# A change to a kernel

A Trainium2 kernel in raw Bass. Each change is traced through the code before it is run; then its result is given, and at the end why.

## The inputs

From the reference program:

~~~python
kernel_name = 'mk_macaron_d2_jaxref_r8_332c07'
~~~

The reference program's inputs, by name, type and shape:

~~~text
L0_attn_x: float32 [4, 1024, 128]
L0_attn_w_qkv: float32 [3072, 128]
L0_attn_w_out: float32 [128, 1024]
L0_attn_b_out: float32 [128]
L0_ffn_ln1_weight: float32 [128]
L0_ffn_ln1_bias: float32 [128]
L0_ffn_ln2_weight: float32 [128]
L0_ffn_ln2_bias: float32 [128]
L0_ffn_qkv_weight: float32 [192, 128]
L0_ffn_proj_weight: float32 [128, 128]
L0_ffn_router_weight: float32 [8, 128]
L0_ffn_moe_w1: float32 [8, 128, 256]
L0_ffn_moe_w2: float32 [8, 256, 128]
L1_attn_A: float32 [32, 32]
L1_attn_Bm: float32 [32, 128]
L1_attn_C: float32 [128, 32]
L1_attn_D: float32 [128, 128]
L1_attn_ln_w: float32 [128]
L1_attn_ln_b: float32 [128]
L1_attn_W1: float32 [512, 128]
L1_attn_b1: float32 [512]
L1_attn_W2: float32 [128, 512]
L1_attn_b2: float32 [128]
L1_ffn_w1: float32 [512, 128]
L1_ffn_b1: float32 [512]
L1_ffn_w2: float32 [128, 512]
L1_ffn_b2: float32 [128]
~~~

## The kernel

This version passes the check below. Parts that the changes do not touch are left out, as marked.

~~~python
import concourse.bass as bass
from concourse import mybir
from contextlib import ExitStack
F32 = mybir.dt.float32
F16 = mybir.dt.float16
U32 = mybir.dt.uint32
ALU = mybir.AluOpType
ACT = mybir.ActivationFunctionType
AX = mybir.AxisListType
NB, SEQ, D = 4, 1024, 128
GROUPS = SEQ // 128
EPS = 1e-5
MASKED = -1e30
ONE = 1
# ... lines 15 to 21 left out
FC = 4
STATE = 32
def causal_moe_ffn(nc, S, tag, s_weights, weights_loaded):
# ... lines 25 to 28 left out
    with ExitStack() as ctx:
# ... lines 30 to 34 left out
        def sem(name):
            sems.append(ctx.enter_context(nc.semaphore(f"{tag}_{name}")))
# ... lines 37 to 50 left out
        after = sb("after", [128, NB, D])
# ... lines 52 to 73 left out
        def grp(t, g):
            return t[:, bass.ds(g, 1), :, :].rearrange("p a s d -> p (a s) d")
        with nc.Block() as block:
            @block.sync
            def _(sp):
# ... lines 79 to 81 left out
            def _(pool):
# ... lines 83 to 123 left out
            def _(act):
# ... lines 125 to 182 left out
            def _(pe):
# ... lines 184 to 187 left out
                def p_turn1(g):
# ... lines 189 to 191 left out
                def p_qkv(g):
# ... lines 193 to 197 left out
                def p_turn2(g):
# ... lines 199 to 201 left out
                def p_proj(g):
# ... lines 203 to 207 left out
                def p_turn3(g):
                    pe.wait_ge(s_xn2, ONE + g + 1)
                    turn_tiles(xn2, s_turn3)
                def p_router(g, b):
# ... lines 212 to 263 left out
            def _(dve):
# ... lines 265 to 349 left out
                def v_weights(g, b):
                    dve.wait_ge(s_gexp, ONE + g + 1)
                    dve.tensor_reduce(gsmall[:, 1, :], gate[:, :, :], AX.X, ALU.add)
                    dve.drain()
                    dve.reciprocal(gsmall[:, 2, :], gsmall[:, 1, :])
                    dve.drain()
                    dve.scalar_tensor_tensor(gate[:, :, :], gate[:, :, :], 0.5,
                                             gsmall[:, 2, :].unsqueeze(2).broadcast_to([128, NB, EXPERTS]),
                                             ALU.mult, ALU.mult)
                    dve.drain()
                    for s in range(NB):
                        dve.max(top[:, s, :], gate[:, s, :])
                    dve.drain()
                    for s in range(NB):
                        dve.max_index(topi[:, s, :], top[:, s, :], gate[:, s, :])
                    dve.drain()
                    dve.tensor_copy(topf[:, :, :], topi[:, :, :])
                    dve.drain()
                    ids = expert_ids[:, :].unsqueeze(1).unsqueeze(1).broadcast_to([128, NB, TOP_K, EXPERTS])
                    best = lambda t: t[:, :, 0:TOP_K].unsqueeze(3).broadcast_to([128, NB, TOP_K, EXPERTS])
                    dve.tensor_tensor(pick[:, :, :, :], ids, best(topf), ALU.is_equal)
                    dve.drain()
                    dve.tensor_tensor(pick[:, :, :, :], pick[:, :, :, :], best(top), ALU.mult)
                    dve.drain()
                    dve.tensor_tensor(weight[b][:, :, :], pick[:, :, 0, :], pick[:, :, 1, :], ALU.add)
                    dve.drain()
                def add_expert(g, b, e):
                    dve.wait_ge(s_down, ONE + EXPERTS * g + e + 1)
                    dve.wait_ge(s_add, ONE + EXPERTS * g + e)
                    xg = grp(x, g)
                    for s in range(NB):
                        last = dve.scalar_tensor_tensor(xg[:, s, :], down[e % 2][:, s * 128:(s + 1) * 128],
                                                        weight[b][:, s, e:e + 1], xg[:, s, :],
                                                        ALU.mult, ALU.add)
                    last.then_inc(s_add, 1)
                def residual(g):
                    xg = grp(x, g)
                    dve.scalar_tensor_tensor(xg, after[:, :, :], 0.5, xg, ALU.mult, ALU.add)
                    dve.drain()
                def between(g, b, e, front, back):
                    if e == 0 and back:
                        v_values(g + 1)
                    if e == 1 and back:
                        v_heads(g + 1)
                    if e == 2 and front:
                        v_norm1(g + 2, b)
                    if e == 3 and back:
                        v_after(g + 1, 1 - b)
                    if e == 4 and back:
                        v_norm2(g + 1)
                        residual(g + 1)
                    if e == 5 and front:
                        v_scores(g + 2)
                    if e == 6 and front:
                        v_shift(g + 2)
                    if e == 6 and back:
                        v_logits(g + 1)
                    if e == 7 and back:
                        v_weights(g + 1, 1 - b)
                def group(g, b, front, back):
                    if front:
                        v_stats(g + 2)
                    for e in range(EXPERTS):
                        add_expert(g, b, e)
                        between(g, b, e, front, back)
# ... lines 415 to 451 left out
def routed_ffn_and_recurrence(nc, S, out, s_store):
# ... lines 453 to 458 left out
    with ExitStack() as ctx:
# ... lines 460 to 480 left out
        after = sb("after", [128, NB, D])
# ... lines 482 to 489 left out
        NORMS, FFNS = ("a", "p", "r", "z"), ("a", "r", "z")
# ... lines 491 to 498 left out
        mixed, resid = sb("mixed", [128, NB, D]), sb("resid", [128, NB, D])
        hidden = {k: [sb(f"h_{k}{c}", [128, 512]) for c in range(FC)] for k in FFNS}
        sgn = sb("sgn", [128, 2, FC, 128])
        alpha = sb("alpha", [128, FC + 1])
        scan = [bank(f"scan{i}") for i in range(2)]
# ... lines 504 to 510 stand in the diff
        s_stats, s_root = sem("stats_done"), sem("root_done")
        s_stats2, s_root2 = sem("stats2_done"), sem("root2_done")
        s_xn1, s_turn1, s_ln1T = sem("xn1_done"), sem("turned1"), sem("ln1T_done")
# ... lines 514 to 523 left out
        k_nT = {k: sem(f"nT_{k}") for k in NORMS}
# ... lines 525 to 527 left out
        k_x = {k: sem(f"x_{k}") for k in FFNS}
        s_step, s_tanh, s_out, s_zero = sem("step_product"), sem("tanh_done"), sem("mixed_product"), sem("zero_state")
        s_sign, s_bin, s_bturn, s_bready = (ctx.enter_context(nc.semaphore(n)) for n in
                                            ("m_signs", "m_binarised", "m_bin_turned", "m_bin_ready"))
        first = [sum(NB - u for u in range(t)) for t in range(NB)]
        bw1 = S["bin1"][:, :].rearrange("p (c d) -> p c d", d=D)
        bw2 = S["bin2"][:, :].rearrange("p (c h) -> p c h", h=128)
        def real(g):
            return 0 <= g < GROUPS
        def clip(g):
            return min(max(g, 0), GROUPS)
# ... lines 539 to 547 stand in the diff
                for s in sems:
                    sp.sem_inc(s, ONE)
                for g in range(GROUPS):
                    sp.wait_ge(k_x["z"], ONE + g + 1)
# ... lines 552 to 555 left out
            def _(pool):
                def power(out_, in_):
                    pool.tensor_tensor(out_, in_, minus_half[:, 0:NB], ALU.pow)
# ... lines 559 to 589 left out
                def rsqrt(k, g):
                    pool.wait_ge(k_stats[k], ONE + g + 1)
                    pool.wait_ge(k_xn[k], ONE + g)
                    pool.tensor_tensor(kroot[k][:, 0, :], kmv[k][:, :, 1], epsilon[:, 0:NB], ALU.add)
                    pool.drain()
                    pool.tensor_tensor(kroot[k][:, 1, :], kroot[k][:, 0, :], minus_half[:, 0:NB],
                                       ALU.pow).then_inc(k_root[k], 1)
                def routed(m, g):
                    if real(m + 2):
                        a1(m + 2)
                    if real(g - 1):
                        rsqrt("r", g - 1)
# ... lines 602 to 609 left out
                rsqrt("a", 0)
                a1(3)
                a2(2)
# ... lines 613 to 626 stand in the diff
                    for s in range(NB):
                        dve.bn_stats(stats[:, s, :], grp(g)[:, s, :])
                    dve.drain()
# ... lines 630 to 632 left out
                def v_norm1(g):
                    dve.wait_ge(s_root, ONE + g + 1)
                    dve.wait_ge(s_turn1, ONE + g)
                    for s in range(NB):
                        dve.tensor_scalar(hs[g % 2][:, s, :], grp(g)[:, s, :], mv[:, s, 0:1], roots[:, 1, s:s + 1],
                                          ALU.subtract, ALU.mult)
                    for s in range(NB):
                        last = dve.tensor_scalar(xn1[:, s, :], grp(g)[:, s, :], mv[:, s, 0:1], roots[:, 4, s:s + 1],
# ... lines 641 to 708 left out
                def v_weights(g):
# ... lines 710 to 734 left out
                def add_expert(g, e):
                    dve.wait_ge(s_down, ONE + EXPERTS * g + e + 1)
                    dve.wait_ge(s_add, ONE + EXPERTS * g + e)
                    for s in range(NB):
                        last = dve.scalar_tensor_tensor(grp(g)[:, s, :], down[:, s * 128:(s + 1) * 128],
                                                        weight[g % 2][:, s, e:e + 1], grp(g)[:, s, :],
                                                        ALU.mult, ALU.add)
                    last.then_inc(s_add, 1)
                def residual(g):
                    dve.scalar_tensor_tensor(grp(g), after[:, :, :], 0.5, grp(g), ALU.mult, ALU.add)
                    dve.drain()
                def k_statistics(k, g, src):
                    for s in range(NB):
                        dve.bn_stats(kstats[k][:, s, :], src[:, s, :])
                    dve.drain()
                    for s in range(NB):
                        last = dve.bn_aggr(kmv[k][:, s, :], kstats[k][:, s, :])
                    last.then_inc(k_stats[k], 1)
                def k_norm(k, g, src):
                    dve.wait_ge(k_root[k], ONE + g + 1)
                    dve.wait_ge(k_turn[k], ONE + g)
                    for s in range(NB):
                        last = dve.tensor_scalar(xn[k][g % 2][:, s, :], src[:, s, :], kmv[k][:, s, 0:1],
                                                 kroot[k][:, 1, s:s + 1], ALU.subtract, ALU.mult)
                    last.then_inc(k_xn[k], 1)
                def v_nT(k, g):
                    dve.wait_ge(k_turn[k], ONE + g + 1)
                    src = misc(k, g)
                    if k == "p":
                        dve.tensor_copy(nT[k][g % 2][:, :].rearrange("p (t s) -> p s t", s=NB),
                                        src[:, :].rearrange("p (s t) -> p s t", s=NB)).then_inc(k_nT[k], 1)
                        return
                    dve.wait_ge(k_up[k], ONE + FC * g)
                    if k == "r":
                        dve.tensor_scalar(nT[k][0][:, :], src[:, :], S["lnw_rnn"], S["lnb_rnn"],
                                          ALU.mult, ALU.add).then_inc(k_nT[k], 1)
                    else:
                        dve.tensor_copy(nT[k][0][:, :], src[:, :]).then_inc(k_nT[k], 1)
                def v_update_bin(k, g):
                    dve.wait_ge(k_down[k], ONE + g + 1)
                    dve.scalar_tensor_tensor(resid[:, :, :], misc(k, g)[:, :].rearrange("p (s d) -> p s d", d=D), 0.5,
                                             rows[:, 3, :].unsqueeze(1).broadcast_to([128, NB, D]), ALU.mult, ALU.add)
                    dve.drain()
                    dve.tensor_tensor(grp(g), grp(g), resid[:, :, :], ALU.add).then_inc(k_x[k], 1)
                    dve.drain()
                def v_mix(g):
                    dve.wait_ge(s_out, ONE + g + 1)
                    dve.tensor_tensor(mixed[:, :, :], post_misc[:, :].rearrange("p (s d) -> p s d", d=D),
                                      xn["p"][g % 2][:, :, :], ALU.add)
                    dve.drain()
                    k_statistics("r", g, mixed)
                def v_resid(g):
                    y = xn["r"][0]
                    dve.drain()
                    dve.tensor_tensor(resid[:, :, :], y[:, :, :],
                                      rows[:, 0, :].unsqueeze(1).broadcast_to([128, NB, D]), ALU.mult)
                    dve.drain()
                    dve.tensor_tensor(resid[:, :, :], resid[:, :, :],
                                      rows[:, 1, :].unsqueeze(1).broadcast_to([128, NB, D]), ALU.add)
                    dve.drain()
                    dve.tensor_tensor(grp(g), grp(g), resid[:, :, :], ALU.add)
                    dve.drain()
                def v_update_mlp(g):
                    dve.wait_ge(k_down["r"], ONE + g + 1)
                    dve.tensor_tensor(grp(g), post_misc[:, :].rearrange("p (s d) -> p s d", d=D), grp(g),
                                      ALU.add).then_inc(k_x["r"], 1)
                    dve.drain()
                def bin_signs():
# ... lines 803 to 809 left out
                    for i, w in enumerate((bw1, bw2)):
# ... lines 811 to 815 left out
                    for i, w in enumerate((bw1, bw2)):
# ... lines 817 to 819 left out
                def bin_weights():
                    for i, (n, b) in enumerate((("bin1", post_misc), ("bin2", pre_misc))):
                        dve.wait_ge(s_bturn, i + 1)
                        dve.tensor_copy(S[n][:, :], b[:, :]).then_inc(s_bready, 1)
                def routed(m, g):
                    front, back, own, post = real(m + 2), real(m + 1), real(m), real(g - 1)
                    if front:
# ... lines 827 to 833 stand in the diff
                    if post:
                        v_mix(g - 1)
                    if (m, g) == (1, -1):
                        v_nT("a", 0)
                    if own:
                        add_expert(m, 1)
                    if back:
                        v_heads(m + 1)
                    if own:
                        add_expert(m, 2)
                    if front:
                        v_norm1(m + 2)
                    if post:
# ... lines 847 to 870 stand in the diff
                        add_expert(m, 6)
                    if (m, g) == (1, -1):
                        v_nT("p", 0)
# ... lines 874 to 904 stand in the diff
                bin_signs()
                v_norm1(0)
                bin_weights()
# ... lines 908 to 932 stand in the diff
                k_statistics("z", g - 1, grp(g - 1))
                k_norm("z", g - 1, grp(g - 1))
                v_nT("z", g - 1)
                v_update_bin("z", g - 1)
# ... lines 937 to 940 left out
            def p_turn1(pe, f):
# ... lines 942 to 944 left out
            def p_qkv(pe, f, s):
# ... lines 946 to 950 left out
            def p_turn2(pe, j):
# ... lines 952 to 955 left out
            def p_proj(pe, j):
# ... lines 957 to 961 left out
            def p_turn3(pe, j):
                pe.wait_ge(s_xn2, ONE + j + 1)
                pe.wait_ge(s_qkv, ONE + NB * clip(j + 2))
                turn_tiles(xn2, s_turn3, turn)
            def p_router(pe, j):
# ... lines 967 to 972 left out
            def up_whole(pe, m, c, g):
                pe.wait_ge(s_h, ONE + CHUNKS * m + max(c - 1, 0))
                if c < 2:
                    pe.wait_ge(k_h["a"], ONE + FC * clip(g + 1))
                    pe.wait_ge(k_h["r"], ONE + FC * clip(g - 1))
                    pe.wait_ge(k_h["z"], ONE + FC * clip(g - 2))
                nc.tensor.matmul(up[c % 2][:, :], w1[:, c * 128:(c + 1) * 128], x2T[m % 2][:, :],
                                 start=True, stop=True).then_inc(s_up, 1)
            def up_half(pe, m, c, half, g):
                if half == 0:
                    pe.wait_ge(s_h, ONE + CHUNKS * m + max(c - 1, 0))
                    if c < 2:
                        pe.wait_ge(k_h["a"], ONE + FC * clip(g + 1))
                        pe.wait_ge(k_h["r"], ONE + FC * clip(g - 1))
                        pe.wait_ge(k_h["z"], ONE + FC * clip(g - 2))
                part = slice(256 * half, 256 * half + 256)
                ins = nc.tensor.matmul(up[c % 2][:, part], w1[:, c * 128:(c + 1) * 128], x2T[m % 2][:, part],
# ... lines 990 to 992 left out
            def down_tile(pe, m, e, s):
# ... lines 994 to 1001 left out
            def k_turn_tiles(pe, k, g):
                pe.wait_ge(k_xn[k], ONE + g + 1)
                if k == "a":
                    pe.wait_ge(k_nT["p"], ONE + g)
                    if g == 0:
                        pe.wait_ge(s_bready, 2)
# ... lines 1008 to 1015 stand in the diff
                    pe.wait_ge(k_nT[k], ONE + g + 1)
                if (k, g) == ("a", 0):
                    pe.wait_ge(s_bready, 2)
# ... lines 1019 to 1021 left out
                elif before is None:
                    m = clip(g + 2 if k == "a" else GROUPS)
# ... lines 1024 to 1026 left out
                    pe.wait_ge(k_h["r"], ONE + FC * (clip(g - 2) if k == "a" else g if k == "r" else clip(g + 1)))
                    pe.wait_ge(k_h["z"], ONE + FC * (clip(g - 3) if k == "a" else clip(g - 1) if k == "r" else g))
                else:
                    pe.wait_ge(k_h[before[0]], ONE + FC * before[1] + c + 2)
            def k_up_whole(pe, k, g, c, before):
                ring_free(pe, k, g, c, before)
                nc.tensor.matmul(up_bank(k, g, c)[:, :], W1[k][:, c * 128:(c + 1) * 128], nT[k][0][:, :],
                                 start=True, stop=True).then_inc(k_up[k], 1)
            def k_up_half(pe, k, g, c, half, before):
                if half == 0:
                    ring_free(pe, k, g, c, before)
                part = slice(256 * half, 256 * half + 256)
                ins = nc.tensor.matmul(up_bank(k, g, c)[:, part], W1[k][:, c * 128:(c + 1) * 128], nT[k][0][:, part],
                                       start=True, stop=True)
                if half:
                    ins.then_inc(k_up[k], 1)
# ... lines 1043 to 1049 stand in the diff
                                           W2[k][:, c * 128:(c + 1) * 128], start=(c == 0), stop=(c == FC - 1))
                if s == NB - 1:
                    ins.then_inc(k_down[k], 1)
            def input_product(pe, g):
                pe.wait_ge(k_nT["p"], ONE + g + 1)
                pe.wait_ge(k_h["a"], ONE + FC)
                for s in range(NB):
                    part = slice(128 * s, 128 * (s + 1))
                    nc.tensor.matmul(scan[g % 2][0:STATE, part], rnnB[:, :], nT["p"][g % 2][:, part], start=(s == 0),
                                     stop=False, skip_group_check=True)
            def mix_tiles(pe, g, part):
                if part == 0:
# ... lines 1062 to 1067 stand in the diff
                    nc.tensor.matmul(dst, state[g % 2][0:STATE, :].rearrange("p (t s) -> p s t", s=NB)[:, s, :],
                                     rnnC[:, :], start=True, stop=False)
                    ins = nc.tensor.matmul(dst, nT["p"][g % 2][:, :].rearrange("p (t s) -> p s t", s=NB)[:, s, :],
# ... lines 1071 to 1096 stand in the diff
                ups = lambda e: [(up_half, (m, c, half, g)) for c in (2 * e, 2 * e + 1) for half in range(2)
                                 if real(m) and e < EXPERTS]
                order = []
                if real(m):
                    order += [(up_whole, (m, c, g)) for c in range(4)]
                    order += [(down_tile, (m, 0, s)) for s in range(NB)]
                if real(g - 2) and g - 2 != GROUPS - 2:
                    order += [(k_turn_tiles, ("z", g - 2))]
                if real(g - 1):
                    order += [(mix_tiles, (g - 1, i)) for i in range(2)]
                for e in range(EXPERTS):
                    if e:
                        order += ups(e + 1)
                    if real(m) and e:
# ... lines 1111 to 1151 stand in the diff
                def run(order):
                    for f, args in order:
                        f(pe, *args)
                def body(g):
                    b = g % 2
                    plan = slots(g)
                    for t in range(128):
                        last = state[b][:, NB * (t - 1):NB * t] if t else state[1 - b][:, 512 - NB:512]
                        pe.wait_ge(s_tanh, ONE + 128 * g + t)
                        nc.tensor.matmul(scan[b][0:STATE, NB * t:NB * (t + 1)], rnnA[:, :], last, start=False,
                                         stop=(t == 127), skip_group_check=True).then_inc(s_step, 1)
                        run([(f, args) for at, f, args in plan if at == t])
                p_turn1(pe, 0)
                for i, b in enumerate((post_misc, pre_misc)):
# ... lines 1166 to 1169 left out
                for s in range(NB):
                    p_qkv(pe, 0, s)
                run(routed_order(-1, -9))
                run(routed_order(0, -9))
                order = routed_order(1, -9)
                cut = [next(n for n, (f, args) in enumerate(order) if f is down_tile and args[1] == e) for e in (1, 3, 6)]
                run(order[:cut[0]])
                k_turn_tiles(pe, "a", 0)
                run(order[cut[0]:cut[1]])
                for c in range(FC):
                    for half in range(2):
                        k_up_half(pe, "a", 0, c, half, None)
                for s in range(NB):
                    k_down_tile(pe, "a", 0, s)
                run(order[cut[1]:cut[2]])
                k_turn_tiles(pe, "p", 0)
                run(order[cut[2]:])
                input_product(pe, 0)
                pe.wait_ge(s_zero, ONE + 1)
                for g in range(GROUPS):
                    body(g)
# ... lines 1191 to 1214 stand in the diff
                    act.wait_ge(s_turn1, ONE + f + 1)
                    act.wait_ge(s_q, ONE + NB * f)
                    nc.scalar.activation(ln1T[:, :], turn[:, :], ACT.Identity, bias=lnb1[:, :],
# ... lines 1218 to 1241 left out
                def k_gelu(k, g, c, half):
# ... lines 1243 to 1245 left out
                    part = slice(256 * half, 256 * half + 256)
                    ins = nc.scalar.activation(hidden[k][c][:, part], up_bank(k, g, c)[:, part], ACT.Gelu,
# ... lines 1248 to 1250 left out
                def plan_of(g):
                    p, plan = [], slots(g)
                    def until(at, f, *args):
                        return min([at, 127] + [t for t, f_, args_ in plan if f_ is f and args_[:len(args)] == args])
                    for at, f, args in plan:
                        if f is up_whole:
                            p.append((at, gelu, args[:2]))
                        elif f is k_up_whole:
                            p.append((at, k_gelu, args[:3] + (0,)))
                            p.append((at, k_gelu, args[:3] + (1,)))
                        elif f is up_half and args[2]:
                            m, c = args[:2]
                            p.append((until(until(at + 1, down_tile, m, c // 2), up_half, m, c + 2), gelu, (m, c)))
                        elif f is p_turn2:
                            p.append((until(at + 2, p_proj), a_headsT, args))
                        elif f is p_turn1:
                            p.append((until(at + 2, p_qkv), a_ln1T, args))
                        elif f is p_qkv:
                            p.append((until(until(at + 1, p_qkv, args[0], args[1] + 1), p_turn3), a_qkv, args))
                        elif f is p_turn3:
                            p.append((until(at + 2, p_router), a_x2T, args))
                        elif f is k_up_half and args[3]:
                            p += [(until(at + 1 + half, k_down_tile, args[0]), k_gelu, args[:3] + (half,))
                                  for half in range(2)]
                    if real(g + 4):
                        p.append((127, a_exp, (g + 4,)))
                    if real(g + 3):
                        p.append((127, a_gexp, (g + 3,)))
                    return p
                def body(g):
# ... lines 1281 to 1284 left out
                    for t in range(128):
                        act.wait_ge(s_step, ONE + 128 * g + t + 1)
                        nc.scalar.activation(state[b][0:STATE, NB * t:NB * (t + 1)], scan[b][0:STATE, NB * t:NB * (t + 1)],
                                             ACT.Tanh).then_inc(s_tanh, 1)
                        for at, f, args in plan:
                            if min(at, 127) == t:
                                f(*args)
                def group(m, inside):
# ... lines 1293 to 1310 stand in the diff
                    if real(m + 1):
                        a_gexp(m + 1)
                for i, w in enumerate((bw1, bw2)):
# ... lines 1314 to 1317 left out
                a_exp(0)
                group(-1, False)
                group(0, False)
# ... lines 1321 to 1327 stand in the diff
HEADS, HD, BLK, LEVELS = 16, 64, 16, 5
HH = HEADS // 2
FINE = SEQ // BLK
NBLK = [FINE // 2 ** (l + 1) for l in range(1, LEVELS + 1)]
BASE = [FINE + sum(NBLK[:l]) for l in range(LEVELS)]
QBLK = 96
assert BASE[-1] + NBLK[-1] == QBLK - 1
COLS = [SEQ // 2 ** l for l in range(LEVELS + 1)]
COL0 = [sum(COLS[:l]) for l in range(LEVELS + 1)]
# ... lines 1337 to 1341 left out
def attention_layouts(f):
# ... lines 1343 to 1347 left out
    for half in range(2):
        sel[p, half, i, head + HH * half] = 1
    selT = sel.transpose(3, 1, 2, 0).reshape(HEADS, -1)
    own = np.zeros((128, 2, HEADS), np.float32)
    for half in range(2):
        own[p, half, head + HH * half] = 1
    return {
# ... lines 1355 to 1358 left out
        "att_own": own.reshape(128, -1),
# ... lines 1360 to 1368 left out
def attention_memory(nc, ctx, A, load):
# ... lines 1370 to 1374 left out
    for i, n in enumerate(ATT_W):
# ... lines 1376 to 1378 left out
def hierarchical_attention(nc, S, att):
# ... lines 1380 to 1382 left out
    with ExitStack() as ctx:
        sb = lambda n, shape, dt=F32: ctx.enter_context(nc.sbuf_tensor("at_" + n, shape, dt))
        bank = lambda n: ctx.enter_context(nc.psum_tensor("at_" + n, [128, 512], F32))
# ... lines 1386 to 1391 left out
        xT = sb("xT", [128, sum(COLS)])
# ... lines 1393 to 1416 left out
        RING = 4
        ring = [bank(f"ring{i}") for i in range(RING)]
# ... lines 1419 to 1434 left out
        def mn_parts(k):
# ... lines 1436 to 1438 left out
            return [(b, slice(0, 512), slice(512 * j, 512 * (j + 1)), up[:, N_AT + 4:N_AT + 5])
                    for j, b in enumerate(mn_banks[k])]
# ... lines 1441 to 1461 left out
        def weight_use(u):
            c, r = divmod(u, 4)
            half, part = divmod(r, 2)
            return A_ORDER[c], half, 16 * A_ORDER[c] + 8 * part
        with nc.Block() as block:
            @block.sync
            def _(sp):
# ... lines 1469 to 1471 left out
            def _(pool):
# ... lines 1473 to 1502 left out
            def _(act):
# ... lines 1504 to 1533 left out
                def hi_xm(s, c, h):
# ... lines 1535 to 1540 left out
                    nc.scalar.activation(XH[c % 2][:, :, h, :], ring[n % RING][:, :].rearrange("p (q i) -> p q i", i=BLK),
# ... lines 1542 to 1562 left out
                def weights_out(s, u):
                    _, half, q = weight_use(u)
# ... lines 1565 to 1625 left out
            def _(pe):
# ... lines 1627 to 1645 left out
                def xm(s, c, h):
# ... lines 1647 to 1650 left out
                    pe.wait_ge(s_xlo, ONE + 48 * s + max(n - RING + 1, 0))
# ... lines 1652 to 1676 left out
                def denominators(s, coarse):
                    pe.wait_ge(s_sums, ONE + 2 * s + coarse + 1)
                    q, n = (FINE, QBLK - FINE) if coarse else (0, FINE)
                    for i in range(BLK):
                        b, at = divmod(n * i, 512)
# ... lines 1682 to 1706 left out
                def apply_weights(s, ck, half):
# ... lines 1708 to 1713 left out
                    pe.wait_ge(s_ylo, ONE + 32 * s + max(n - RING + 1, 0))
# ... lines 1715 to 1779 left out
            def _(dve):
# ... lines 1781 to 1849 left out
                def all_levels(s):
# ... lines 1851 to 1857 left out
                    for l in range(1, LEVELS + 1):
                        n, b = NBLK[l - 1], BASE[l - 1] - FINE
                        at = spots(den, l)
# ... lines 1861 to 1896 left out
                def weights_out(s, u):
                    _, half, q = weight_use(u)
# ... lines 1899 to 1990 left out
                def factors(i, k):
                    part = slice(16 * i, 16 * i + 16)
# ... lines 1993 to 2034 left out
def macaron_kernel(nc, A, out, phases):
    with ExitStack() as ctx:
# ... lines 2037 to 2063 left out
        with nc.Block() as block:
            @block.sync
            def _(sp):
                for s in range(NB):
                    sp.dma_start(S["x"][:, :, s, :], A["x"][s].rearrange("(g p) d -> p g d", p=128)).then_inc(s_first, 16)
                for loads, signal in ((first, s_first), (experts, s_experts), (others, s_others)):
                    for dst, src in loads:
                        sp.dma_start(dst[tuple(slice(None) for _ in dst.shape)], src).then_inc(signal, 16)
                sp.wait_ge(s_first, 16 * (NB + len(first)))
            @block.vector
            def _(dve):
# ... lines 2075 to 2078 left out
        for i, ph in enumerate(phases):
            if ph != "ffn" or i > 0:
                with nc.Block() as block:
                    @block.sync
                    def _(sp):
# ... lines 2084 to 2093 left out
        with nc.Block() as block:
            @block.sync
            def _(sp):
# ... lines 2097 to 2136 left out
~~~

## The check

Each version is built for the chip and then run in the instruction-level simulator with its race detector on. The run must end, and the outputs must be finite and agree with the reference within bounds. A version can fail by a data race, a semaphore race, a deadlock, NaN or inf, wrong values, a read of memory that it has not written, or a refusal by the build. The simulator fills memory that was never written with NaN and refuses most reads of bytes that still belong to an earlier tile.

## Change 1, to the kernel above

~~~diff
--- before.py
+++ after.py
@@ -504,7 +504,8 @@
         up, down, turn = [bank(f"up{i}") for i in range(2)], bank("down"), bank("turn")
         post_misc, pre_misc = bank("post_misc"), bank("pre_misc")
         RING = [up[0], up[1], down]
-        FIRST = {"a": 0, "r": FC, "z": 2 * FC}
+        FIRST = {"a": 0, "r": FC, "z": 2 * FC, ("r", GROUPS - 2): 3 * FC, ("z", GROUPS - 2): 4 * FC, ("r", GROUPS - 1): 0,
+                 ("z", GROUPS - 1): FC}
         W1 = {"a": S["bin1"], "r": S["mlp1"], "z": S["bin1"]}
         W2 = {"a": S["bin2"], "r": S["mlp2"], "z": S["bin2"]}
         BIAS = {"a": 0, "r": FC, "z": 0}
@@ -539,9 +540,9 @@
         def grp(g):
             return x[:, g, :, :]
         def misc(k, g):
-            return pre_misc if k in ("a", "p") or (k, g) == ("z", GROUPS - 2) else post_misc
+            return pre_misc if k in ("a", "p") or (k, g) in (("z", GROUPS - 3), ("z", GROUPS - 2)) else post_misc
         def up_bank(k, g, c):
-            return (post_misc, scan[1])[c % 2] if (k, g) == ("a", 0) else RING[(FIRST[k] + c) % 3]
+            return (post_misc, scan[1])[c % 2] if (k, g) == ("a", 0) else RING[(FIRST.get((k, g), FIRST[k]) + c) % 3]
         with nc.Block() as block:
             @block.sync
             def _(sp):
@@ -613,14 +614,20 @@
                 rsqrt("p", 0)
                 query_key(3)
                 rsqrt("a", 1)
-                for g in range(GROUPS + 1):
+                for g in range(GROUPS - 2):
                     routed(g + 2, g)
                     if real(g + 2):
                         rsqrt("a", g + 2)
-                    if real(g + 1):
-                        rsqrt("p", g + 1)
+                    rsqrt("p", g + 1)
                     if real(g - 1):
                         rsqrt("z", g - 1)
+                g = GROUPS - 2
+                rsqrt("r", g - 1)
+                rsqrt("p", g + 1)
+                rsqrt("z", g - 1)
+                for g in (GROUPS - 1, GROUPS):
+                    rsqrt("r", g - 1)
+                    rsqrt("z", g - 1)
             @block.vector
             def _(dve):
                 def v_stats(g):
@@ -827,7 +834,7 @@
                         v_stats(m + 2)
                     if own:
                         add_expert(m, 0)
-                    if real(g - 2) and g - 2 != GROUPS - 2:
+                    if real(g - 2):
                         v_nT("z", g - 2)
                     if back:
                         v_values(m + 1)
@@ -847,24 +854,23 @@
                         k_norm("r", g - 1, mixed)
                     if own:
                         add_expert(m, 3)
+                        add_expert(m, 4)
                     if back:
                         v_after(m + 1)
-                    if post and g < GROUPS:
+                    if post:
                         v_nT("r", g - 1)
+                    if (m, g) == (1, -1):
+                        v_update_bin("a", 0)
+                        k_statistics("p", 0, grp(0))
                     if own:
-                        add_expert(m, 4)
+                        add_expert(m, 5)
                     if back:
                         v_norm2(m + 1)
                         residual(m + 1)
                     if real(g + 1) and g >= 0:
                         v_nT("a", g + 1)
-                    if post and g < GROUPS:
+                    if post:
                         v_resid(g - 1)
-                    if (m, g) == (1, -1):
-                        v_update_bin("a", 0)
-                        k_statistics("p", 0, grp(0))
-                    if own:
-                        add_expert(m, 5)
                     if (m, g) == (1, -1):
                         k_norm("p", 0, grp(0))
                     if own:
@@ -874,31 +880,60 @@
                     if own:
                         add_expert(m, 7)
                         dve.drain()
-                    if back:
+                def logits_and_scores(m):
+                    if real(m + 1):
                         v_logits(m + 1)
-                    if front:
+                    if real(m + 2):
                         v_scores(m + 2)
                         v_shift(m + 2)
                 def dense(g):
                     if real(g + 2):
                         k_statistics("a", g + 2, grp(g + 2))
                         k_norm("a", g + 2, grp(g + 2))
-                    if real(g + 1):
-                        v_update_bin("a", g + 1)
-                        k_statistics("p", g + 1, grp(g + 1))
-                        k_norm("p", g + 1, grp(g + 1))
+                    logits_and_scores(g + 2)
+                    v_update_bin("a", g + 1)
+                    k_statistics("p", g + 1, grp(g + 1))
+                    k_norm("p", g + 1, grp(g + 1))
                     if real(g - 1):
                         v_update_mlp(g - 1)
                         k_statistics("z", g - 1, grp(g - 1))
-                    if real(g + 1):
-                        v_nT("p", g + 1)
+                    v_nT("p", g + 1)
                     if real(g - 1):
                         k_norm("z", g - 1, grp(g - 1))
                     if real(g - 2):
                         v_update_bin("z", g - 2)
+                    if real(g + 3):
+                        v_weights(g + 3)
+                def last_but_one(g):
+                    v_nT("a", g + 1)
+                    v_nT("z", g - 2)
+                    v_mix(g - 1)
+                    k_norm("r", g - 1, mixed)
+                    v_update_bin("a", g + 1)
+                    v_nT("r", g - 1)
+                    k_statistics("p", g + 1, grp(g + 1))
+                    v_resid(g - 1)
+                    k_norm("p", g + 1, grp(g + 1))
+                    v_nT("p", g + 1)
+                    v_update_mlp(g - 1)
+                    k_statistics("z", g - 1, grp(g - 1))
+                    k_norm("z", g - 1, grp(g - 1))
+                    v_update_bin("z", g - 2)
+                def last(g):
+                    v_nT("z", g - 2)
+                    v_mix(g - 1)
+                    k_norm("r", g - 1, mixed)
+                    v_update_bin("z", g - 2)
+                    v_nT("r", g - 1)
+                    v_resid(g - 1)
+                    v_update_mlp(g - 1)
+                    k_statistics("z", g - 1, grp(g - 1))
+                    k_norm("z", g - 1, grp(g - 1))
+                    v_nT("z", g - 1)
+                    v_update_bin("z", g - 1)
                 for half in state:
-                    last = dve.memset(half[:, :], 0.0)
-                last.then_inc(s_zero, 1)
+                    zeroed = dve.memset(half[:, :], 0.0)
+                zeroed.then_inc(s_zero, 1)
                 dve.memset(scores[:, :, :, :], MASKED)
                 dve.drain()
                 v_stats(0)
@@ -908,25 +943,26 @@
                 v_scores(0)
                 v_shift(0)
                 routed(-1, -9)
+                logits_and_scores(-1)
                 v_weights(0)
                 routed(0, -9)
+                logits_and_scores(0)
                 v_weights(1)
                 k_statistics("a", 0, grp(0))
                 k_norm("a", 0, grp(0))
                 routed(1, -1)
+                logits_and_scores(1)
                 v_weights(2)
                 k_statistics("a", 1, grp(1))
                 k_norm("a", 1, grp(1))
-                for g in range(GROUPS):
+                for g in range(GROUPS - 2):
                     routed(g + 2, g)
                     dense(g)
-                    if real(g + 3):
-                        v_weights(g + 3)
+                last_but_one(GROUPS - 2)
+                last(GROUPS - 1)
                 g = GROUPS
-                v_nT("z", g - 2)
                 v_mix(g - 1)
                 k_norm("r", g - 1, mixed)
-                v_update_bin("z", g - 2)
                 v_nT("r", g - 1)
                 v_resid(g - 1)
                 v_update_mlp(g - 1)
@@ -1008,8 +1044,9 @@
                 elif k == "p":
                     pe.wait_ge(k_x["a"], ONE + g + 1)
                 elif k == "z":
-                    pe.wait_ge(k_x["z"], ONE + (g if g != GROUPS - 2 else 0))
-                    pe.wait_ge(k_nT["p"], ONE + clip(g + 2))
+                    pe.wait_ge(k_x["z"], ONE + g)
+                    if misc(k, g) is pre_misc:
+                        pe.wait_ge(k_nT["p"], ONE + GROUPS)
                 turn_tiles(xn[k][g % 2], k_turn[k], misc(k, g))
             def ring_free(pe, k, g, c, before):
                 if c == 0:
@@ -1043,7 +1080,7 @@
             def k_down_tile(pe, k, g, s):
                 if s == 0:
                     pe.wait_ge(k_h[k], ONE + FC * (g + 1))
-                    if k == "z" and g < GROUPS - 2:
+                    if k == "z" and misc(k, g) is post_misc and g < GROUPS - 1:
                         pe.wait_ge(k_x["r"], ONE + g + 2)
                 for c in range(FC):
                     ins = nc.tensor.matmul(misc(k, g)[:, s * 128:(s + 1) * 128], hidden[k][c][:, s * 128:(s + 1) * 128],
@@ -1062,6 +1099,7 @@
                     pe.wait_ge(s_tanh, ONE + 128 * (g + 1))
                     pe.wait_ge(k_nT["z"], ONE + clip(g if g < GROUPS - 1 else g - 1))
                     pe.wait_ge(k_x["z"], ONE + clip(g - 1))
+                    pe.wait_ge(k_x["r"], ONE + g)
                     pe.wait_ge(k_h["a"], ONE + FC)
                 for s in (2 * part, 2 * part + 1):
                     dst = post_misc[:, s * 128:(s + 1) * 128]
@@ -1071,26 +1109,23 @@
                                            rnnD[:, :], start=False, stop=True)
                 if part:
                     ins.then_inc(s_out, 1)
-            NS = {up_whole: 900, k_up_whole: 900, up_half: 480, down_tile: 500, k_turn_tiles: 1000, p_turn1: 1000, p_turn2: 1000, p_turn3: 1000,
-                  p_qkv: 740, p_proj: 1000, p_router: 500, k_up_half: 480, k_down_tile: 1000, input_product: 900,
-                  mix_tiles: 1000}
             def between(e, m, f, j, g):
                 out_ = []
-                if e == 2 and real(j):
+                if e == 3 and real(j):
                     out_ += [(p_turn2, (j,))]
-                if e == 3 and real(j):
+                if e == 4 and real(j):
                     out_ += [(p_proj, (j,))]
-                if e == 3 and real(g - 1):
+                if e == 4 and real(g - 1):
                     out_ += [(k_turn_tiles, ("r", g - 1))]
-                if e == 4 and real(f):
+                if e == 5 and real(f):
                     out_ += [(p_turn1, (f,))]
-                if e == 4 and g >= 0 and real(g + 1):
+                if e == 5 and g >= 0 and real(g + 1):
                     out_ += [(k_turn_tiles, ("a", g + 1))]
-                if e == 5 and real(f):
+                if e == 6 and real(f):
                     out_ += [(p_qkv, (f, s)) for s in range(NB)]
-                if e == 6 and real(j):
+                if e == 7 and real(j):
                     out_ += [(p_turn3, (j,))]
-                if e == 7 and real(j):
+                if e == 7 and real(j) and g < 0:
                     out_ += [(p_router, (j,))]
                 return out_
             def routed_order(m, g):
@@ -1111,41 +1146,62 @@
                         order += [(down_tile, (m, e, s)) for s in range(NB)]
                     order += between(e, m, m + 2, m + 1, g)
                 return order
+            def k_ups(k, i, before, cs):
+                return [(k_up_half, (k, i, c, half, before)) for c in cs for half in range(2)]
+            def k_run(k, i, before, cs):
+                return [(k_up_whole, (k, i, c, before)) for c in cs]
+            def k_downs(k, i, part):
+                return [(k_down_tile, (k, i, s)) for s in part]
             def dense_order(g):
-                a, r, z = (k if real(i) else None for k, i in (("a", g + 1), ("r", g - 1), ("z", g - 2)))
-                ups = lambda k, i, before, cs: [(k_up_half, (k, i, c, half, before)) for c in cs for half in range(2)
-                                                if k]
-                wholes = lambda k, i, before, cs: [(k_up_whole, (k, i, c, before)) for c in cs if k]
-                downs = lambda k, i, part: [(k_down_tile, (k, i, s)) for s in part if k]
-                ra, rr = ("a", g + 1) if a else None, ("r", g - 1)
-                order = wholes(a, g + 1, None, range(3))
-                order += ups(a, g + 1, None, (3,))
-                order += ups(r, g - 1, ra, (0, 1))
-                order += downs(a, g + 1, range(NB))
-                order += ups(r, g - 1, ra, (2, 3))
-                order += ups(z, g - 2, rr, (0,))
-                order += downs(r, g - 1, (0, 1))
-                order += ups(z, g - 2, rr, (1,))
-                order += downs(r, g - 1, (2, 3))
-                order += ups(z, g - 2, rr, (2,))
-                if a:
-                    order += [(k_turn_tiles, ("p", g + 1))]
-                order += ups(z, g - 2, rr, (3,))
-                if a:
-                    order += [(input_product, (g + 1,))]
-                order += downs(z, g - 2, range(NB))
+                a, r, z = ("a", g + 1), ("r", g - 1), ("z", g - 2)
+                order = k_run(*a, None, range(FC))
+                if real(g + 3):
+                    order += [(p_router, (g + 3,))]
+                if real(g - 1):
+                    order += k_ups(*r, a, (0, 1))
+                order += k_downs(*a, range(NB))
+                if real(g - 1):
+                    order += k_ups(*r, a, (2, 3))
+                if real(g - 2):
+                    order += k_ups(*z, r, (0,))
+                if real(g - 1):
+                    order += k_downs(*r, (0, 1))
+                if real(g - 2):
+                    order += k_ups(*z, r, (1,))
+                if real(g - 1):
+                    order += k_downs(*r, (2, 3))
+                if real(g - 2):
+                    order += k_ups(*z, r, (2,))
+                order += [(k_turn_tiles, ("p", g + 1))]
+                if real(g - 2):
+                    order += k_ups(*z, r, (3,))
+                order += [(input_product, (g + 1,))]
+                if real(g - 2):
+                    order += k_downs(*z, range(NB))
                 return order
+            def last_orders(g):
+                r, z = ("r", g - 1), ("z", g - 2)
+                if g == GROUPS - 2:
+                    a = ("a", g + 1)
+                    order = [(k_turn_tiles, a)] + k_run(*a, None, range(FC)) + [(k_turn_tiles, z)]
+                    order += [(mix_tiles, (g - 1, i)) for i in range(2)] + k_downs(*a, range(NB)) + [(k_turn_tiles, r)]
+                    order += k_ups(*r, a, range(FC)) + k_ups(*z, r, (0,)) + k_downs(*r, (0, 1)) + [(k_turn_tiles, ("p", g + 1))]
+                    order += k_ups(*z, r, (1,)) + k_downs(*r, (2, 3)) + k_ups(*z, r, (2, 3)) + [(input_product, (g + 1,))]
+                    return order + k_downs(*z, range(NB))
+                late = ("z", g - 1)
+                order = [(k_turn_tiles, z)] + k_run(*z, None, range(FC)) + [(mix_tiles, (g - 1, i)) for i in range(2)]
+                order += k_downs(*z, range(NB)) + [(k_turn_tiles, r)] + k_ups(*r, z, range(FC)) + k_downs(*r, range(NB))
+                return order + [(k_turn_tiles, late)] + k_ups(*late, r, range(FC)) + k_downs(*late, range(NB))
             def slots(g):
-                order = routed_order(g + 2, g) + dense_order(g)
-                tied = lambda n: n > 0 and (order[n][0] in (up_whole, k_up_whole) and order[n - 1][0] is order[n][0]
-                                            or order[n][0] is down_tile and order[n][1][1] == 0)
-                total = sum(NS[f] for n, (f, _) in enumerate(order) if not tied(n))
-                at, slot, out_ = 0, 0, []
+                order = routed_order(g + 2, g) + dense_order(g) if real(g + 2) else last_orders(g)
+                runs = (up_whole, k_up_whole)
+                slot, out_ = 0, []
                 for n, (f, args) in enumerate(order):
-                    if not tied(n):
-                        slot = int(128 * (at + NS[f] / 2) / total) if n else 0
-                        at += NS[f]
+                    tied = n > 0 and (f in runs and order[n - 1][0] is f or n < 8 and f is down_tile)
+                    if n and not tied:
+                        slot += 1
                     out_.append((slot, f, args))
+                assert slot < 127
                 return out_
             @block.tensor
             def _(pe):
@@ -1191,24 +1247,10 @@
                 g = GROUPS
                 mix_tiles(pe, g - 1, 0)
                 mix_tiles(pe, g - 1, 1)
-                k_turn_tiles(pe, "z", g - 2)
-                for c in range(FC):
-                    for half in range(2):
-                        k_up_half(pe, "z", g - 2, c, half, None)
-                for s in range(NB):
-                    k_down_tile(pe, "z", g - 2, s)
-                k_turn_tiles(pe, "r", g - 1)
-                for c in range(FC):
-                    for half in range(2):
-                        k_up_half(pe, "r", g - 1, c, half, ("z", g - 2))
-                for s in range(NB):
-                    k_down_tile(pe, "r", g - 1, s)
-                k_turn_tiles(pe, "z", g - 1)
-                for c in range(FC):
-                    for half in range(2):
-                        k_up_half(pe, "z", g - 1, c, half, ("r", g - 1))
-                for s in range(NB):
-                    k_down_tile(pe, "z", g - 1, s)
+                for k, before in (("r", ("z", g - 2)), ("z", ("r", g - 1))):
+                    k_turn_tiles(pe, k, g - 1)
+                    run(k_ups(k, g - 1, before, range(FC)))
+                    run(k_downs(k, g - 1, range(NB)))
             @block.scalar
             def _(act):
                 def a_ln1T(f):
@@ -1293,18 +1335,18 @@
                     for c in range(CHUNKS):
                         if real(m):
                             gelu(m, c)
-                        if c == 7 and real(m + 1):
+                        if c == 9 and real(m + 1):
                             a_headsT(m + 1)
                         if c == 7 and inside:
                             for cc in range(FC):
                                 for half in range(2):
                                     k_gelu("a", 0, cc, half)
-                        if c == 9 and real(m + 2):
+                        if c == 13 and real(m + 2):
                             a_ln1T(m + 2)
-                        if c == 11 and real(m + 2):
+                        if c == 15 and real(m + 2):
                             for s in range(NB):
                                 a_qkv(m + 2, s)
-                        if c == 13 and real(m + 1):
+                        if c == 15 and real(m + 1):
                             a_x2T(m + 1)
                     if real(m + 2):
                         a_exp(m + 2)
@@ -1321,7 +1363,7 @@
                 group(1, True)
                 for g in range(GROUPS):
                     body(g)
-                for k, g in (("z", GROUPS - 2), ("r", GROUPS - 1), ("z", GROUPS - 1)):
+                for k, g in (("r", GROUPS - 1), ("z", GROUPS - 1)):
                     for c in range(FC):
                         for half in range(2):
                             k_gelu(k, g, c, half)
~~~

### Trace

1. Hunks in order, GROUPS = 8.
   - `FIRST`, `misc`, `up_bank`: new ring offsets for r/z of groups 6 and 7; z5 and z6 now use `pre_misc`.
   - Pool: the loop runs to g = 5, then the last groups' `rsqrt` calls are written out.
   - DVE `routed`: `v_after`, `v_nT("r")`, `v_update_bin("a", 0)` and experts shift; logits and scores leave it.
   - DVE `dense`, `last_but_one`, `last`, tail: new order.
   - PE `k_turn_tiles`, `k_down_tile`, `mix_tiles`: altered waits on `k_x`, `k_nT`.
   - PE `between`, `dense_order`, `last_orders`, `slots`: one item per scan step, router moved, tail shortened.
   - ACT `group`: later positions. ACT tail: only r7 and z7 remain.

2. Ring banks. In body 6, a7 takes RING 0,1,2,0, r5 takes 1,2,0,1 and z4 takes 2,0,1,2, a continuous sequence. In body 7, z5 is 2,0,1,2, r6 (12..15) is 0,1,2,0 and z6 (16..19) is 1,2,0,1. The tail's r7 starts at 0, where z6 chunk 2 last was, yet its `before` wait counts only two z6 chunks. Does r7 overwrite it early? No: z6's `k_down_tile` precedes it on PE and waits `k_h["z"]` >= ONE + 28, so all four z6 gelus are done. z7 at 4 continues r7.

3. The `before is None` waits for z5: `k_h["r"]` >= ONE + 4 * clip(6) = 25, given by r0..r5 by body 6; `k_h["z"]` >= 21, given by z0..z4. Both can be met before r6. This closes.

4. Misc banks. z5's turn in body 7 writes `pre_misc` and waits `k_nT["p"]` >= 9, so p7 has been read. z6's turn waits `k_x["z"]` >= 7, so z5's product has been read. `mix_tiles(6)` waits `k_x["r"]` >= 7 (r0..r5) and `k_x["z"]` >= 6 (z0..z4), which frees `post_misc`. z4's down in body 6 waits `k_x["r"]` >= 7, after r5's update. The tail's mix 7 waits `k_x["r"]` >= 8. These orders hold.

5. Pool against DVE. In body 6 the DVE takes statistics r5, p7, z5 and Pool does r5, p7, z5. Then both do r6, z6, r7, z7. The order agrees.

6. Slots. For g = 2..5, the first eight items share slot 0. The routed rest is 1 turn + 2 mixes + 24 half ups + 28 downs + 10 between items = 65; dense adds 32, with the four a ups as one slot. The last slot is about 97, so `assert slot < 127` holds. Bodies 6 and 7 are shorter.

7. ACT must do each item no later than the PE slot that needs it, and no earlier than one slot before the slot that produces it. PE step t waits `s_tanh` >= ONE + 128 * g + t, so it runs at most one step ahead of ACT. For up halves, `until` caps the gelu at `down_tile` and at the up two chunks on. For dense r with first slot s, chunk 0's gelu halves land at s + 2 and s + 3, while r chunk 3 starts at s + 10 (s + 6 in body 6). Router: `p_turn3` lies two slots before it, so `a_x2T` lands on the router's slot. These bodies fit.

8. ACT `group` before the scan. `a_headsT` after gelu 9 needs `p_turn2`, which PE issues after expert 3's downs. `a_ln1T` after gelu 13 needs `p_turn1`, after expert 5. `a_qkv` after gelu 15 needs qkv after expert 6. Each PE predecessor needs only gelus already done, so no cycle appears there.

9. Body 7 is the first plan holding two z groups. Its slots, from `last_orders(7)`: turn z5 0; z5 run 1; mixes 2, 3; z5 downs 4..7; turn r6 8; r6 ups 9..16; r6 downs 17..20; turn z6 21; z6 ups 22..29; z6 downs 30..33. Where does ACT put the gelus of z6? For `k_up_half` with half 1: `(until(at + 1 + half, k_down_tile, args[0]), k_gelu, args[:3] + (half,))`. Here `args[0]` is only `"z"`, and `until` returns the minimum of `at` and every slot where `args_[:len(args)] == args`. The prefix `("z",)` matches z5's downs too.

10. By hand: z6 chunk 0's second half stands at slot 23, so the candidate is 24, but the matches are 4..7 and 30..33. The minimum is 4. All eight z6 gelu halves get position 4. r6 is unharmed, since its only "r" downs are 17..20. `plan_of` is untouched by the diff.

11. Consequence: after tanh 4 of body 7, ACT comes to `k_gelu("z", 6, 0, 0)`, whose input is the PE product of slot 22. `k_gelu`'s opening lines are left out; a gelu that consumes `up_bank` needs a wait on `k_up["z"]` there. ACT then stands still. The Trainium skill (PSUM page) states that the ScalarE queue is strict FIFO, so tanh 5 cannot pass it. PE issues step 5, then at step 6 waits `s_tanh` >= ONE + 896 + 6, which needs tanh 5. PE never reaches slot 22, so `k_up["z"]` never rises. The cycle is closed on every schedule.

12. Weighing: bank reuse, waits and slot counts hold where printed. The elided router and turn waits remain unseen, but the relative order of those PE items is kept. The misplaced z6 gelus give a certain mutual wait in body 7, with no print of a builder check that would find it earlier. Were the wait absent, a race would replace it, which is less likely. The forecast is a hang in the simulator.

Verdict before the run: it deadlocks (chance of passing: 4 in 100).

### Result

The version deadlocked.

~~~text
DeadlockException: Deadlock detected!
simulate(): machine quiescent with 41 timeline(s) still parked — deadlock:
  core 0 I-10542: parked on SemWait { wait: SyncWait { sync_type: semaphore, id: 228, ant_name: Some("m_down_z"), wait_mode: sem_ge_imm, wait_value: Some(7), wait_reg: None }, receive_overhead_ns: 7 }
  core 0 I-14766: parked on SemWait { wait: SyncWait { sync_type: semaphore, id: 233, ant_name: Some("m_tanh_done"), wait_mode: sem_ge_imm, wait_value: Some(903), wait_reg: None }, receive_overhead_ns: 29 }
  core 0 I-17882: parked on SemWait { wait: SyncWait { sync_type: semaphore, id: 222, ant_name: Some("m_up_z"), wait_mode: sem_ge_imm, wait_value: Some(26), wait_reg: None }, receive_overhead_ns: 4 }
[cut]
~~~

## Trying a fix

Steps 9 to 11 found it. PE is parked at `m_tanh_done` 903 = 1 + 896 + 6, ACT at `m_up_z` 26 = 1 + 24 + 1, and `m_down_z` 7 is the DVE's z5 update. The remaining parked entries are cut. The cap must match the group too; other printed caps are unambiguous.

~~~diff
--- before.py
+++ after.py
@@ -1313,5 +1313,5 @@
                             p.append((until(at + 2, p_router), a_x2T, args))
                         elif f is k_up_half and args[3]:
-                            p += [(until(at + 1 + half, k_down_tile, args[0]), k_gelu, args[:3] + (half,))
+                            p += [(until(at + 1 + half, k_down_tile, *args[:2]), k_gelu, args[:3] + (half,))
                                   for half in range(2)]
                     if real(g + 4):
~~~

With the group in the prefix, z6 matches only slots 30 to 33, so its gelus fall at 24 to 30, each after its product and by the first down tile. Bodies with one group per key keep their plans, and no semaphore count changes. The rest of body 7 and the tail now run for the first time; their printed `pre_misc`, `post_misc` and ring orders hold, leaving a modest risk in left-out waits. Chance of passing: 88 in 100.

The patched version passed the check.

The run confirms the forecast: the mutual wait is gone, and the rest of body 7 and the tail pass the check, though the patched version was not run on a chip. The patch cures the fault, adds no wait and gives up no part of the change. The forecast's left-out waits stay unread. Another place to mend is `last_orders(7)`: with z6 back in the tail the prefix would be unambiguous, but the shortened tail would be lost.

## Why change 1 failed

The deciding rule comes from the code's waits and the Trainium skill's strict FIFO for the ScalarE queue (PSUM page): a wait placed in the ACT plan before the tanh that its own producer needs can never be met. What protected the untouched line before was `dense_order`, which put one z group in each plan, while z6 and z7 ran in the tail outside `slots`. A chip would hang likewise; not run.

The trace in hindsight. Step 10 decided it. In step 11 the `k_gelu` wait rested on left-out lines; the message's parked wait on `m_up_z` settles it.

Step 6 says "For g = 2..5" with "10 between items". That holds for g = 2 and 3. At g = 4, `real(f)` fails and 5 remain; at g = 5, `real(j)` fails too and 2 remain, without the router. The last slots are 97, 97, 92 and 88, so the assert still holds.

Step 1's "z5 and z6 now use `pre_misc`" is true of the new code, but z5 alone moves, since z6 already did.

To carry over. When a change puts a second group of the same kind into one plan, check every helper that looks up slots by a prefix of the arguments. Recompute its result for both groups, even if the helper itself is untouched.
